# A change to a kernel

A Trainium2 kernel in raw Bass. Each change is traced through the code before it is run; then its result is given, and at the end why.

## The inputs

From the reference program:

~~~python
kernel_name = 'mk_flamingo_gated_d4_seqx_r8_9b8439'
~~~

The reference program's inputs, by name, type and shape:

~~~text
x: float32 [4, 256, 128]
ctx_1024: float32 [4, 256, 128]
g_xattn: float32 [4]
g_ffn: float32 [4]
L0_xattn_Wq: float32 [128, 128]
L0_xattn_bq: float32 [128]
L0_xattn_Wk: float32 [128, 128]
L0_xattn_bk: float32 [128]
L0_xattn_Wv: float32 [128, 128]
L0_xattn_bv: float32 [128]
L0_xattn_Er: float32 [256, 8]
L0_ffn_gate_w: float32 [2, 128]
L0_ffn_w1: float32 [2, 128, 512]
L0_ffn_b1: float32 [2, 512]
L0_ffn_w2: float32 [2, 512, 128]
L0_ffn_b2: float32 [2, 128]
L0_ffn_sw1: float32 [128, 512]
L0_ffn_sb1: float32 [512]
L0_ffn_sw2: float32 [512, 128]
L0_ffn_sb2: float32 [128]
L1_ffn_gate_w: float32 [6, 128]
L1_ffn_gate_b: float32 [6]
L1_ffn_ew1: float32 [6, 128, 128]
L1_ffn_ew2: float32 [6, 128, 128]
L1_ffn_ew3: float32 [6, 128, 128]
L1_ffn_fc1: float32 [128, 128]
L1_ffn_fc2: float32 [128, 128]
L1_ffn_fc3: float32 [128, 128]
L2_xattn_igate_kernel: float32 [384, 4]
L2_xattn_igate_bias: float32 [4]
L2_xattn_fgate_kernel: float32 [384, 4]
L2_xattn_fgate_bias: float32 [4]
L2_xattn_rms_scale: float32 [32]
L2_ffn_wg: float32 [8, 128]
L2_ffn_w1: float32 [8, 256, 128]
L2_ffn_w3: float32 [8, 256, 128]
L2_ffn_w2: float32 [8, 128, 256]
L3_xattn_W_Q: float32 [16, 128, 8]
L3_xattn_W_K: float32 [16, 128, 8]
L3_xattn_W_V: float32 [16, 128, 8]
L3_xattn_g_w: float32 [128, 128]
L3_xattn_g_b: float32 [128]
L3_xattn_out_w: float32 [128, 128]
L3_xattn_out_b: float32 [128]
L3_ffn_router_w: float32 [4, 128, 4]
L3_ffn_router_b: float32 [4, 4]
L3_ffn_ln_g: float32 [4, 4, 128]
L3_ffn_ln_b: float32 [4, 4, 128]
L3_ffn_w1: float32 [4, 4, 128, 512]
L3_ffn_b1: float32 [4, 4, 512]
L3_ffn_w2: float32 [4, 4, 512, 128]
L3_ffn_b2: float32 [4, 4, 128]
~~~

## The kernel

This version passes the check below. Parts that the changes do not touch are left out, as marked.

~~~python
from contextlib import ExitStack
import numpy as np
import concourse.bass as bass
from concourse import mybir
F32 = mybir.dt.float32
BF16 = mybir.dt.bfloat16
ALU = mybir.AluOpType
ACT = mybir.ActivationFunctionType
AX = mybir.AxisListType.X
P = 128
D = 128
S = 256
T = 4
HALF = T * P
NB = HALF // S
# ... lines 16 to 21 left out
E1, E2, E3, L3 = 6, 8, 4, 4
# ... lines 23 to 28 left out
SEGMENTS = [("att0", 0), ("att0", 1), ("ffn0", 0), ("ffn0", 1), ("att1", 0), ("ffn1", 0), ("att1", 1),
            ("ffn1", 1), ("att2", 0), ("att2", 1), ("ffn2", 0), ("ffn2", 1), ("att3", 0), ("att3", 1)]
SEGMENTS += [(f"moe{l}", hf) for l in range(L3) for hf in range(2)]
def steps_of(segments):
    special = {
        ("ffn0", 1): [("body1", "ffn0", 1), ("tail", "ffn0", 0), ("scores", "att1", 0), ("body2", "ffn0", 1)],
        ("att1", 0): [("body1", "att1", 0), ("body2", "att1", 0), ("tail", "att1", 0), ("head", "ffn1", 0),
                      ("tail", "ffn0", 1)],
# ... lines 37 to 42 stand in the diff
    out = [("head",) + segments[0]]
    for k, seg in enumerate(segments):
        before = segments[k - 1] if k else None
        after = segments[k + 1] if k + 1 < len(segments) else None
# ... lines 47 to 63 left out
    at, n = {}, 0
    for name, w in parts:
        at[name] = (n, w)
# ... lines 67 to 93 left out
        self.bank, self.filled, self.drained, self.free = bank, n, n, max(n - banks, 0)
def plan(steps):
    rings = {"a": [0, 1], "d": [2, 3], "s": [4, 5], "o": [6, 7]}
    count = {r: 0 for r in rings}
    turns = {}
# ... lines 99 to 102 left out
    for part, name, hf in steps:
# ... lines 104 to 174 left out
                use("o", "y", e)
    return turns
def body_experts(name, part):
# ... lines 178 to 183 stand in the diff
CHUNKS = {"ffn1": 1, "ffn2": I2}
FFN1_ORDER = (6, 0, 1, 2, 3, 4, 5)
def body_heads(part):
    return range(0, MH // 2) if part == "body1" else range(MH // 2, MH)
def build(nc, x_in, ctx_in, ctxT_in, small_in, w0_in, w1_in, w2_in, w3_in, out, segments=SEGMENTS):
    with ExitStack() as stack:
# ... lines 190 to 193 left out
        X = sb("X", [P, 2, T, D])
        XN = sb("XN", [P, 2, T, D])
        XT = sb("XT", [P, 2, HALF])
# ... lines 197 to 227 left out
        rt = sb("rt", [P, 2 * T * 64])
        lg = sb("lg", [P, T * 8])
        pr = sb("pr", [P, T * 8])
        combs = [sb(f"comb{hf}", [P, T * 8]) for hf in range(2)]
        rs4 = sb("rs4", [P, T * 2])
        csum = [sb(f"csum{hf}", [P, T]) for hf in range(2)]
        combT = rt[32:32 + E3, 0:HALF]
        ps = [stack.enter_context(nc.psum_tensor(f"bank{i}", [P, 512], F32)) for i in range(8)]
        def sm(name, rows=P):
            a, w = SMALL[name]
            return small[0:rows, a:a + w]
# ... lines 239 to 248 left out
        def few(name, cols):
            at, n = ROWS[name]
            return small[at:at + n, SMALL["rows"][0]:SMALL["rows"][0] + cols]
# ... lines 252 to 289 left out
        stage = {(k, hf): nc.dram_tensor(f"parts_{k}_{hf}", (3, P, HALF), BF16, kind="Internal").ap()
# ... lines 291 to 307 left out
        norm_done = [sem(f"norm_done{h}") for h in range(2)]
        var_ready = sem("var_ready")
        rstd_ready = sem("rstd_ready")
        act_filled, act_drained = sem("act_filled"), sem("act_drained")
        dve_filled, dve_drained = sem("dve_filled"), sem("dve_drained")
# ... lines 313 to 316 left out
        logits_ready = sem("logits_ready")
        weights_ready = sem("weights_ready")
# ... lines 319 to 328 left out
        comb_ready = sem("comb_ready")
        xe_ready = sem("xe_ready")
        step = sem("dve_step")
# ... lines 332 to 338 left out
        turns = plan(steps)
# ... lines 340 to 342 left out
        def _(sp):
# ... lines 344 to 381 left out
            sp.wait_ge(norm_done[1], NORM["att0"] + 1)
            for l in range(2):
                sp.dma_start(w3[l], w3_in[l]).then_inc(w3_loaded[l], 16)
            if "ffn2" in dev:
                for hf in range(2):
                    sp.wait_ge(norm_done[hf], NORM["ffn1"] + 1)
# ... lines 388 to 392 left out
            if "moe2" in dev:
                for l in range(L3 - 2):
                    for hf in range(2):
                        sp.wait_ge(norm_done[hf], NORM[f"moe{l}"] + 1)
                    sp.dma_start(w3[l], w3_in[l + 2]).then_inc(w3_loaded[l], 16)
            ov = out.rearrange("(h t p) d -> h p t d", h=2, p=P)
            for hf in range(2):
                sp.wait_ge(x_done[hf], 1)
                sp.dma_start(ov[hf], X[:, hf, :, :]).then_inc(out_stored, 16)
            sp.wait_ge(out_stored, 32)
        @block.gpsimd
        def _(pool):
# ... lines 405 to 411 left out
            def rsqrt(n):
                pool.wait_ge(var_ready, seen(var_ready))
# ... lines 414 to 416 left out
            for part, name, hf in steps:
                if (part, name, hf) in (("scores", "att1", 0), ("body1", "ffn1", 0)):
                    hq = int(name == "ffn1")
                    pool.wait_ge(ctx_loaded, 32)
                    pool.wait_ge(norm_done[hq], NORM["att1"])
                    for dl in range(H):
# ... lines 423 to 425 left out
                        pool.tensor_tensor(sprod[dl % 4][:, :, 0:w], XN[:, hq, :, HD * dl:D], CX[:, hq, :, 0:w],
                                           ALU.mult).then_inc(prod_ready, 1)
# ... lines 428 to 445 left out
        def _(act):
            seen = Tally()
            act.wait_ge(small_loaded, 16)
            act.activation(TG[:, :], sm("gates"), ACT.Tanh).then_inc(tanh_done, 1)
            def drain(turn, dst, func=ACT.Copy, **kw):
# ... lines 451 to 454 left out
                act.activation(dst, src, func, **kw).then_inc(act_drained, 1)
            def head_sqrt(hf):
                act.wait_ge(headvar_ready, hf + 1)
                act.activation(RS[:, 0:T * H], VE[:, 0:T * H], ACT.Sqrt).then_inc(headsqrt_ready, 1)
# ... lines 459 to 465 stand in the diff
                at = {k[2:]: v for k, v in turns.items() if k[:2] == (name, hf)}
                if part == "head":
                    if name == "att3":
                        drain(at["a", "v"], V3[hf])
                    drain(at["a", "xt"], XT[:, hf, :])
                    if name[:3] == "moe":
                        drain(at["a", "xh"], turned[:, hf, :])
                if name == "att0" and part == "body1":
                    for c in range(8):
                        turn = at["a", "rel", c]
                        act.wait_ge(act_filled, turn.filled)
                        act.activation(relO[:, :, 16 * c:16 * (c + 1)],
                                       BANK[turn.bank].rearrange("p (u c) -> p c u", c=NB * H), ACT.Copy)\
                           .then_inc(act_drained, 1)
                if name == "att0" and part == "body2":
                    for i in range(NB * H + 4):
                        if i < NB * H:
# ... lines 483 to 486 left out
                            act.activation(pr_[:, P:3 * P], BANK[turn.bank][:, P:3 * P], ACT.Exp,
                                           bias=negmax[:, i % 4, 1:2]).then_inc(score_drained, 1)
# ... lines 489 to 491 left out
                if name == "ffn0" and part[:4] == "body":
                    for k in ((0, 1) if part == "body1" else (2,)):
                        e = FFN0_ORDER[k]
                        for c in range(F0):
# ... lines 496 to 498 left out
                            drain(at["a", "h", e, c], hidden[:, k % 2, c, :], ACT.Relu,
                                  bias=sm("s0b1")[:, e * F0 + c:e * F0 + c + 1])
                        if k == 0:
                            for m in range(2):
                                drain(at["a", "masked", m], turned[:, m, :])
                if (part, name, hf) in (("body2", "ffn0", 1), ("scores", "att1", 1)):
                    sc1 = sc1_of[int(name == "att1")]
# ... lines 506 to 512 stand in the diff
                        if e not in body_experts(name, part):
                            continue
# ... lines 515 to 520 stand in the diff
                    act.wait_ge(astep, seen(astep))
                    act.activation(row[1], row[1], ACT.Exp, scale=-1.0).then_inc(astep, 1)
                    act.wait_ge(astep, seen(astep))
                    act.activation(row[1], row[1], ACT.Ln, bias=sm("ones", MH)[:, 0:1]).then_inc(flog_ready, 1)
                if name == "att2" and part[:4] == "body":
                    for h in body_heads(part):
                        act.wait_ge(dexp_in, seen(dexp_in))
                        act.activation(decay[h % 2], decay[h % 2], ACT.Exp).then_inc(dexp_ready, 1)
# ... lines 529 to 535 left out
                if name == "att3" and part[:4] == "body":
                    b = int(part == "body2")
                    for g in range(H // 4):
                        if (part, hf, 2 * g) == PROJECT_0:
                            drain(turns["att3", 0, "a", "yt"], turned[:, 0, :])
# ... lines 541 to 547 left out
                if name == "att3" and part == "tail" and hf == 1:
                    drain(at["a", "yt"], turned[:, hf, :])
                if name[:3] == "moe":
                    l = int(name[3])
                    if part == "head" and l == 0:
                        weights(name)
                    for e in body_experts(name, part):
# ... lines 555 to 561 stand in the diff
                if (part, name, hf) in (("body2", "ffn1", 1), ("body2", "att2", 0)):
                    act.wait_ge(emarg_ready, seen(emarg_ready))
                    act.activation(row[0], row[0], ACT.Exp, scale=-1.0).then_inc(em_ready, 1)
                before = (part, name, hf)
        @block.tensor
        def _(pe):
# ... lines 568 to 575 left out
            def turn_tiles(turn, src):
                b_ = bank(turn, act_drained)
# ... lines 578 to 580 left out
            def tokens(turn, lhsT, rhs, n, ring=(dve_drained, dve_filled)):
                b_ = bank(turn, ring[0])
                for t in range(T):
                    last = mm(b_[:, t * n:(t + 1) * n], lhsT[:, t * P:(t + 1) * P], rhs, start=True, stop=True)
                last.then_inc(ring[1], 1)
            def feats(turn, w, rhs, drained, filled):
                mm(bank(turn, drained), w, rhs, start=True, stop=True).then_inc(filled, 1)
            def inputs(name, hf, at):
                pe.wait_ge(norm_done[hf], NORM[name])
# ... lines 590 to 596 left out
                                  start=(first and t == 0 and c == 0), stop=(c == n - 1))
                if close:
                    last.then_inc(out_filled, 1)
            def ffn_weights(name):
# ... lines 601 to 606 stand in the diff
                turn_tiles(yt, y3)
                pe.wait_ge(act_drained, yt.drained)
                tokens(turns["att3", hf, "d", "proj"], turned[:, hf, :], sm("row"), D)
            def blocks_turned(turn, src, ring):
# ... lines 611 to 618 left out
            for part, name, hf in steps:
                at = {k[2:]: v for k, v in turns.items() if k[:2] == (name, hf)}
                if name == "att0" and part == "head":
                    inputs(name, hf, at)
                    pe.wait_ge(act_drained, at["a", "xt"].drained)
                    feats(at["d", "q"], sm("wq"), XT[:, hf, :], dve_drained, dve_filled)
                    pe.wait_ge(ctxT_loaded[hf], 16)
                    feats(at["d", "k"], sm("wk"), CT[:, hf, :], dve_drained, dve_filled)
                    tokens(at["d", "v"], CT[:, hf, :], sm("wv"), D)
                if name == "att0" and part == "body1":
# ... lines 629 to 631 left out
                    for c in range(16):
                        b_ = bank(at["d", "rel", c], dve_drained)
# ... lines 634 to 638 left out
                        if c % 2:
                            b_ = bank(at["a", "rel", c // 2], act_drained)
# ... lines 641 to 645 left out
                if name == "att0" and part == "body2":
                    pe.wait_ge(stacked_k[hf], 16 * len(RUNS_B))
                    pe.wait_ge(dve_drained, at["d", "rel", 15].drained)
                    pe.wait_ge(act_drained, at["a", "rel", 7].drained)
                    for i in range(NB * H + 6):
# ... lines 651 to 660 left out
                        if 2 <= i < NB * H + 2:
                            n = i - 2
                            pt = bank(at["d", "probs", n], dve_drained)
# ... lines 664 to 668 left out
                        if 3 <= i < NB * H + 3:
# ... lines 670 to 672 left out
                            if n == 0:
                                pe.wait_ge(dve_drained, at["d", "v"].drained)
                                pe.wait_ge(consts_done, 1)
                            if n % 8 == 0:
                                clear(turn, act_drained)
                            pe.wait_ge(dve_drained, at["d", "probs", n].drained)
# ... lines 679 to 730 left out
                if name in ("ffn1", "ffn2"):
                    E, C = EXPERTS[name], CHUNKS[name]
# ... lines 733 to 763 left out
                if name == "att2" and part[:4] == "body":
# ... lines 765 to 777 left out
                    def values(h, b):
                        turn = at["s", "outT", g]
                        if (h, b) == (2 * g, 0):
                            clear(turn, score_drained)
                        pe.wait_ge(dve_drained, at["d", "scores", h, b].drained)
                        c_ = cmat[b]
                        o_, c0 = BANK[turn.bank][64 * (h % 2):64 * (h % 2) + MD + 1, :], S * b
                        mm(o_[:, c0:c0 + S], V33[:, hf, 2 * b, h, :], c_[:, 0:S], start=False)
                        last = mm(o_[:, c0 + P:c0 + S], V33[:, hf, 2 * b + 1, h, :], c_[:, S:S + P], start=False, stop=True)
                        if (h, b) == (2 * g + 1, NB - 1):
                            last.then_inc(score_filled, 1)
# ... lines 789 to 806 left out
                if name == "att3" and part == "head":
                    feats(at["d", "k"], sm("rwk"), CT[:, hf, :], dve_drained, dve_filled)
                    feats(at["d", "ks"], sm("rwks"), CT[:, hf, :], dve_drained, dve_filled)
                    tokens(at["a", "v"], CT[:, hf, :], sm("rwv"), D, (act_drained, act_filled))
                    inputs(name, hf, at)
                    pe.wait_ge(act_drained, at["a", "xt"].drained)
                    feats(at["d", "q"], sm("rwq"), XT[:, hf, :], dve_drained, dve_filled)
                    feats(at["d", "qs"], sm("rwqs"), XT[:, hf, :], dve_drained, dve_filled)
                    tokens(at["d", "gate"], XT[:, hf, :], sm("rgw"), D)
                if name == "att3" and part[:4] == "body":
# ... lines 817 to 819 left out
                    def retained(b, p_):
# ... lines 821 to 823 left out
                        pe.wait_ge(dve_drained, at["d", "diag", b, p_].drained)
                        pe.wait_ge(act_drained, at["a", "off", b, p_ // 2].drained)
# ... lines 826 to 841 left out
                    for p_ in range(H // 2):
                        if (part, hf, p_) == PROJECT_0:
                            project(0)
                        if p_ % 2 == 0:
                            b_ = bank(at["a", "off", b, p_ // 2], act_drained)
# ... lines 847 to 851 left out
                        b_ = bank(at["d", "diag", b, p_], dve_drained)
# ... lines 853 to 867 left out
                if name[:3] == "moe":
                    l = int(name[3])
                    w_ = w3[l % 2]
                    wa = w_[:, 0:W3["w1"][1]].rearrange("p (e c f) -> p e c f", e=E3, c=F0)
                    wb = w_[:, W3["w2"][0]:].rearrange("p (e c d) -> p e c d", e=E3, c=F0)
                    def down(e):
                        second(at["o", "y", e], F0, lambda c: wb[:, e, c, :], e % 2, act_drained,
                               at["a", "h", e, F0 - 1].drained)
                    if part == "head":
# ... lines 877 to 890 stand in the diff
                            for t in range(T):
# ... lines 892 to 903 stand in the diff
            def settle(last):
                last.then_inc(step, 1)
                dve.wait_ge(step, seen(step))
            def rsqrt(last):
                last.then_inc(var_ready, 1)
# ... lines 909 to 922 left out
            def split(src, out_sem):
# ... lines 924 to 931 left out
                settle(dve.tensor_copy(part[:, 1, :], ftmp))
                dve.tensor_tensor(part[:, 2, :], ftmp, part[:, 1, :], ALU.subtract).then_inc(out_sem, 1)
            def bc(ap, shape, axis):
                return ap.unsqueeze(axis).broadcast_to(shape)
            def take(turn):
                dve.wait_ge(dve_filled, turn.filled)
                return BANK[turn.bank]
# ... lines 939 to 946 stand in the diff
                mine = bc(K, [P, T, E, E], 3)
                other = bc(K, [P, T, E, E], 2)
                low = bc(sm("low").rearrange("p (e f) -> p e f", e=8)[:, 0:E, 0:E], [P, T, E, E], 1)
                dve.tensor_tensor(gt, other, mine, ALU.is_gt)
# ... lines 951 to 970 stand in the diff
                                                ALU.mult, ALU.add)
            def distance_scores(hf, distances):
                sc1 = sc1_of[hf]
                if distances[0] == 0:
                    settle(dve.memset(sc1, NEG))
                for dl in distances:
                    dve.wait_ge(prod_ready, seen(prod_ready))
                    pb = sprod[dl % 4][:, :, 0:D - HD * dl].rearrange("p t (h e) -> p t h e", e=HD)
                    dve.tensor_reduce(sc1[:, :, dl:H, dl], pb, AX, ALU.add).then_inc(prod_used, 1)
                dve.wait_ge(prod_used, seen(prod_used, len(distances)))
            def mlstm_gates(stage, hf):
# ... lines 982 to 1000 left out
                else:
                    begin()
                    dve.tensor_tensor(row[0], row[0], row[3], ALU.add).then_inc(emarg_ready, 1)
                    dve.tensor_scalar(negrun[hf], row[3], -1.0, None, ALU.mult).then_inc(rows_ready, 1)
                    return
                last.then_inc(step, 1)
                seen(step)
            def mlstm_values(g, hf):
# ... lines 1009 to 1015 left out
                dve.tensor_tensor(mout[:, :, 2 * g:2 * g + 2, :], o_[:, :, :, 0:MD], bc(n_, [P, T, 2, MD], 3),
                                  ALU.mult).then_inc(out_drained, 1)
                dve.wait_ge(out_drained, turn.drained)
            def begin():
                dve.wait_ge(step, seen.last(step))
            def mlstm_norm(stage, hf):
# ... lines 1022 to 1030 left out
                elif stage == 2:
                    begin()
                    dve.tensor_scalar(VE[:, 0:T * MH], flat_n, 1.0 / MD, 1e-6, ALU.mult, ALU.add).then_inc(var_ready, 1)
# ... lines 1034 to 1045 left out
                last.then_inc(step, 1)
                seen(step)
            def retention_norm(stage, hf):
# ... lines 1049 to 1051 left out
                if stage == 0:
                    dve.wait_ge(out_drained, turns["att3", hf, "o", "out", 1, 1].drained)
# ... lines 1054 to 1084 left out
                last.then_inc(step, 1)
                seen(step)
            def projected(stage, hf):
                x, xn, xh = X[:, hf, :, :], XN[:, hf, :, :], XH[:, hf, :, :]
                turn = turns["att3", hf, "d", "proj"]
                if stage == 0:
                    dve.wait_ge(y3_ready, hf + 1)
                    dve.tensor_tensor(gates3[hf], take(turn).rearrange("p (t d) -> p t d", t=T),
                                      bc(sm("rob"), [P, T, D], 1), ALU.add).then_inc(dve_drained, 1)
                    return
                if stage == 1:
                    dve.wait_ge(dve_drained, turn.drained)
                    last = residual("att3", hf, gates3[hf])
                else:
                    begin()
                    last = norm_stage((stage - 2) % 4, *((x, xn) if stage < 6 else (xn, xh)))
                if stage in (4, 8):
                    last.then_inc(var_ready, 1)
                    return
                if stage == 9:
                    last.then_inc(norm_done[hf], 1)
# ... lines 1106 to 1111 stand in the diff
                        last = dve.bn_stats(st6[:, t, :], src[:, t, :])
                elif stage == 1:
                    for t in range(T):
                        last = dve.bn_aggr(mv[:, t, :], st6[:, t, :])
                elif stage == 2:
                    last = dve.tensor_scalar(VE[:, 0:T], mv[:, :, 1], 1e-5, None, ALU.add)
                else:
                    dve.wait_ge(rstd_ready, seen(rstd_ready))
                    for t in range(T):
                        last = dve.tensor_scalar(dst[:, t, :], src[:, t, :], mv[:, t, 0:1], RS[:, t:t + 1],
                                                 ALU.subtract, ALU.mult)
                return last
            for hf in range(2):
                dve.wait_ge(x_loaded[hf], 16)
                layernorm(X[:, hf, :, :], XN[:, hf, :, :]).then_inc(norm_done[hf], 1)
                if hf == 0:
# ... lines 1128 to 1132 left out
                    dve.tensor_tensor(erp[:, 2, :], erf[:, :], erp[:, 1, :], ALU.subtract).then_inc(er_parts, 1)
            dve.wait_ge(tanh_done, 1)
            for part, name, hf in steps:
                at = {k[2:]: v for k, v in turns.items() if k[:2] == (name, hf)}
                if name == "att0" and part == "head":
                    turn = at["d", "q"]
                    drained(dve.tensor_scalar(fval, take(turn), sm("bq"), HD ** -0.5, ALU.add, ALU.mult), turn)
                    split(fval, parts_ready)
                    turn = at["d", "k"]
                    drained(dve.tensor_scalar(fval, take(turn), sm("bk"), None, ALU.add), turn)
# ... lines 1143 to 1148 left out
                if name == "att0" and part == "body1":
                    if hf == 0:
                        dve.wait_ge(mask_loaded, 16)
                    for c in range(16):
                        turn = at["d", "rel", c]
                        dve.tensor_tensor(relD[:, :, 8 * c:8 * (c + 1)],
# ... lines 1155 to 1160 stand in the diff
                        turn = at["o", "out", g]
                        dve.wait_ge(out_filled, turn.filled)
                        o_ = BANK[turn.bank].rearrange("p (c t a e) -> p c t a e", c=2, t=2, a=4)
                        inv = sums[:, 0:16].rearrange("p (c t a) -> p c t a", c=2, t=2)
                        settle(dve.reciprocal(inv, o_[:, :, :, :, HD]))
# ... lines 1166 to 1171 left out
                    for i in range(NB * H + 2):
# ... lines 1173 to 1178 left out
                        if i >= 2:
                            turn = at["d", "probs", i - 2]
                            dve.tensor_copy(probsT[(i - 2) % 3], take(turn)[:, 0:3 * P]).then_inc(dve_drained, 1)
# ... lines 1182 to 1186 left out
                if name == "ffn0" and part == "head":
                    comb = combs[hf]
# ... lines 1189 to 1191 left out
                    drained(dve.tensor_tensor(comb[:, 0:T], b_[:, :, 0], lg[:, 0:T], ALU.is_ge), turn)
# ... lines 1193 to 1196 left out
                    dve.tensor_tensor(msk[hf][1], XN[:, hf, :, :], msk[hf][0], ALU.subtract).then_inc(masked_ready, 1)
# ... lines 1198 to 1203 left out
                if part == "scores":
# ... lines 1205 to 1210 left out
                    dve.tensor_tensor(sc1, sc1, bc(mx, [P, T, H, H], 3), ALU.subtract).then_inc(shifted1, 1)
# ... lines 1212 to 1215 left out
                if name == "att1" and part == "body1":
                    cx, sc1 = CX[:, hf, :, :], sc1_of[hf]
                    for dl in range(H):
# ... lines 1219 to 1221 left out
                        dve.tensor_tensor(prod1[dl % 3][:, :, 0:w].rearrange("p t (h e) -> p t h e", e=HD),
                                          cx[:, :, 0:w].rearrange("p t (h e) -> p t h e", e=HD),
                                          bc(sc1[:, :, dl:H, dl], [P, T, H - dl, HD], 3), ALU.mult).then_inc(av1_ready, 1)
# ... lines 1225 to 1229 left out
                if name in ("ffn1", "ffn2"):
                    E, C = EXPERTS[name], CHUNKS[name]
                    R = E1 if name == "ffn1" else E2
                    comb = combs[hf]
                if name in ("ffn1", "ffn2") and part == "head":
                    turn = at["d", "logits"]
                    K = lg[:, 0:T * R].rearrange("p (t e) -> p t e", t=T)
                    src = take(turn)[:, 0:T * R].rearrange("p (t e) -> p t e", t=T)
                    if name == "ffn1":
# ... lines 1239 to 1249 stand in the diff
                            u, g = at["d", "up", e, c], at["a", "gate", e, c]
                            k = e * C + c
                            b_ = take(u)
                            dve.wait_ge(act_drained, g.drained)
                            dve.tensor_tensor(hidden[:, e % 2, c, :], b_, gated[:, k % 2, :], ALU.mult)\
                               .then_inc(dve_drained, 1)
                    def gather(e):
# ... lines 1257 to 1262 left out
                        else:
                            for t in range(T):
# ... lines 1265 to 1267 left out
                                else:
                                    last = dve.scalar_tensor_tensor(acc[:, t, :], y[:, t, :], w, acc[:, t, :],
                                                                    ALU.mult, ALU.add)
                        last.then_inc(out_drained, 1)
                        dve.wait_ge(out_drained, turn.drained)
                    if (name, hf, part) == ("ffn1", 0, "body1"):
# ... lines 1274 to 1279 stand in the diff
                            mlstm_gates(2 * (e - 4), 0)
                            mlstm_gates(2 * (e - 4) + 1, 0)
                        if (name, hf, part) == ("ffn2", 0, "body1"):
# ... lines 1283 to 1292 left out
                if name == "att2" and part == "head":
                    turn = at["d", "gates"]
                    drained(dve.tensor_scalar(grow, take(turn)[0:64, :], sm("mgb", 64), None, ALU.add), turn)
# ... lines 1296 to 1300 left out
                if name == "att2" and part[:4] == "body":
# ... lines 1302 to 1318 left out
                    if part == "body2":
                        mlstm_values(0, hf)
                    for h in body_heads(part):
                        dve.wait_ge(dexp_ready, seen(dexp_ready))
                        d_ = decay[h % 2]
                        for b in range(NB):
# ... lines 1325 to 1330 stand in the diff
                                mlstm_gates(2 + NB * (h - 2) + b, 1)
                if name == "att3" and part == "head":
                    def xpos(w, ws, cos, sin):
                        shape = [P, NB, S]
                        turn = at["d", w]
                        drained(dve.tensor_tensor(fval.rearrange("p (b s) -> p b s", b=NB),
# ... lines 1337 to 1339 left out
                        drained(dve.tensor_tensor(ftmp.rearrange("p (b s) -> p b s", b=NB),
# ... lines 1341 to 1347 left out
                    dve.tensor_tensor(gates3[hf], take(turn).rearrange("p (t d) -> p t d", t=T),
                                      bc(sm("rgb"), [P, T, D], 1), ALU.add).then_inc(dve_drained, 1)
                    dve.wait_ge(dve_drained, turn.drained)
                    dve.engine_nop().then_inc(gate3_in, 1)
                if name == "att3" and part[:4] == "body":
# ... lines 1353 to 1360 left out
                    b = int(part == "body2")
                    for p_ in range(H // 2):
                        turn = at["d", "diag", b, p_]
# ... lines 1364 to 1369 stand in the diff
                            projected(0, 0)
                        if (part, hf) == PROJECT_0[0:2] and p_ >= PROJECT_0[2]:
                            k = p_ - PROJECT_0[2]
                            for stage in range(1 + 2 * k, min(3 + 2 * k, 10)):
                                projected(stage, 0)
                    collect(b, 0)
                    collect(b, 1)
                if name[:3] == "moe":
# ... lines 1378 to 1380 left out
                    comb, xe = combs[hf], xe_of[hf]
                    def expert_input(e):
# ... lines 1383 to 1385 left out
                        dve.tensor_scalar(xe[e % 2], turned[:, hf, :], sm("lng")[:, k:k + 1], sm("lnb")[:, k:k + 1],
                                          ALU.mult, ALU.add).then_inc(xe_ready, 1)
                if name[:3] == "moe" and part == "head":
                    dve.wait_ge(act_drained, at["a", "xh"].drained)
                    expert_input(0)
                    expert_input(1)
                    turn = at["d", "logits"]
                    K = lg[:, 0:T * E3].rearrange("p (t e) -> p t e", t=T)
# ... lines 1394 to 1401 stand in the diff
                if name[:3] == "moe" and part == "body1":
                    turn = at["d", "combT"]
                    drained(dve.tensor_copy(combT, take(turn)[0:E3, :]), turn)
                    turn = at["d", "bias"]
# ... lines 1406 to 1410 left out
                if name[:3] == "moe" and part[:4] == "body":
# ... lines 1412 to 1420 left out
                    for e in body_experts(name, part):
                        if (name, hf, e) == ("moe0", 0, 1):
                            for stage in range(8):
                                retention_norm(stage, 1)
                        if e + 2 < E3:
                            expert_input(e + 2)
                        if e:
                            gather(e - 1)
                    if part == "body2":
# ... lines 1430 to 1436 stand in the diff
                                projected(stage, 1)
                    elif name[:3] != "moe":
                        if name == "att2":
                            begin()
                        layernorm(X[:, hf, :, :], XN[:, hf, :, :]).then_inc(norm_done[hf], 1)
                    elif name != "moe3":
                        layernorm(znew, XH[:, hf, :, :]).then_inc(norm_done[hf], 1)
# ... lines 1444 to 1476 left out
        at, w = columns[name]
# ... lines 1478 to 1541 left out
~~~

## The check

Each version is built for the chip and then run in the instruction-level simulator with its race detector on. The run must end, and the outputs must be finite and agree with the reference within bounds. A version can fail by a data race, a semaphore race, a deadlock, NaN or inf, wrong values, a read of memory that it has not written, or a refusal by the build. The simulator fills memory that was never written with NaN and refuses most reads of bytes that still belong to an earlier tile.

## Change 1, to the kernel above

~~~diff
--- before.py
+++ after.py
@@ -37,6 +37,8 @@
         ("ffn1", 0): [("body1", "ffn1", 0), ("body2", "ffn1", 0), ("scores", "att1", 1)],
         ("att1", 1): [("body1", "att1", 1), ("body2", "att1", 1), ("tail", "att1", 1), ("head", "ffn1", 1),
                       ("tail", "ffn1", 0)],
+        ("att2", 1): [("body1", "att2", 1), ("body2", "att2", 1), ("tail", "att2", 0), ("head", "ffn2", 0)],
+        ("ffn2", 0): [("body1", "ffn2", 0), ("body2", "ffn2", 0), ("tail", "att2", 1), ("head", "ffn2", 1)],
         ("att3", 1): [("body1", "att3", 1), ("body2", "att3", 1), ("head", "moe0", 0)],
         ("moe0", 0): [("body1", "moe0", 0), ("tail", "att3", 1), ("body2", "moe0", 0), ("head", "moe0", 1)],
     }
@@ -178,6 +180,9 @@
     n = EXPERTS.get(name, E3)
     return {"body1": range(0, (n + 1) // 2), "body2": range((n + 1) // 2, n)}.get(part, range(0))
 DISTANCES = (range(1, 3), range(3, 5), range(5, 7), range(7, 9), range(9, 11), range(11, 13), range(13, H))
+NORM_BESIDE = {("body1", "att0", 1): ("att0", 0), ("body1", "ffn1", 1): ("ffn1", 0), ("body1", "att2", 0): ("ffn1", 1),
+               ("body2", "att2", 1): ("att2", 0), ("body2", "ffn2", 0): ("att2", 1),
+               ("body1", "ffn2", 1): ("ffn2", 0), ("body1", "att3", 0): ("ffn2", 1)}
 PROJECT_0 = ("body2", 1, 2)
 FFN0_ORDER = (2, 0, 1)
 EXPERTS = {"ffn1": E1 + 1, "ffn2": E2}
@@ -459,7 +464,7 @@
             def weights(name):
                 n = T * {"ffn1": E1, "ffn2": E2}.get(name, E3)
                 act.wait_ge(logits_ready, seen(logits_ready))
-                act.activation(pr[:, 0:n], lg[:, 0:n], ACT.Sigmoid if name == "ffn1" else ACT.Exp)\
+                act.activation(pr[:, 0:n], lg[:, 0:n], ACT.Sigmoid if name == "ffn1" else ACT.Tanh)\
                    .then_inc(weights_ready, 1)
             before = None
             for part, name, hf in steps:
@@ -506,7 +511,7 @@
                     act.wait_ge(shifted1, seen(shifted1))
                     act.activation(sc1, sc1, ACT.Exp, scale=HD ** -0.5).then_inc(expd1, 1)
                 if name in ("ffn1", "ffn2"):
-                    if part == "head":
+                    if (part, name) == ("head", "ffn1"):
                         weights(name)
                     chunks = [(e, c) for e in range(EXPERTS[name]) for c in range(CHUNKS[name])]
                     for k, (e, c) in enumerate(chunks):
@@ -515,6 +520,8 @@
                         if k >= 2:
                             act.wait_ge(dve_drained, at[("d", "up") + chunks[k - 2]].drained)
                         drain(at["a", "gate", e, c], gated[:, k % 2, :], ACT.Silu)
+                        if (name, k) == ("ffn2", 0):
+                            weights(name)
                 if name == "att2" and part == "head":
                     act.wait_ge(dve_drained, at["d", "gates"].drained)
                     act.activation(row[1], grow[32:32 + MH, :], ACT.Abs).then_inc(astep, 1)
@@ -555,7 +562,7 @@
                         for c in range(F0):
                             k = (l * E3 + e) * F0 + c
                             drain(at["a", "h", e, c], hidden[:, e % 2, c, :], ACT.Gelu, bias=sm("b1")[:, k:k + 1])
-                            if part == "body2" and e == 2 and c == 1 and before[0] == "head":
+                            if part == "body2" and e == 2 and c == 3 and before[0] == "head":
                                 weights(before[1])
                     if (part, name, hf) == ("body1", "moe0", 0):
                         head_sqrt(1)
@@ -601,6 +608,10 @@
                 cols, w_ = (W1, w1) if name == "ffn1" else (W2, w2)
                 return [w_[:, cols[k][0]:cols[k][0] + cols[k][1]]
                         .rearrange("p (e c f) -> p e c f", e=EXPERTS[name], c=CHUNKS[name]) for k in ("w1", "w3", "w2")]
+            def moe_logits(name, hf):
+                l = int(name[3])
+                pe.wait_ge(act_drained, turns[name, hf, "a", "xt"].drained)
+                tokens(turns[name, hf, "d", "logits"], XT[:, hf, :], sm("g3w")[:, l * E3:(l + 1) * E3], E3)
             def project(hf):
                 yt = turns["att3", hf, "a", "yt"]
                 pe.wait_ge(y3_ready, seen(y3_ready))
@@ -877,14 +888,19 @@
                         pe.wait_ge(norm_done[hf], NORM[name])
                         turn_tiles(at["a", "xt"], XN[:, hf, :, :] if l == 0 else Z[l % 2][hf])
                         turn_tiles(at["a", "xh"], XH[:, hf, :, :])
-                        pe.wait_ge(act_drained, at["a", "xt"].drained)
-                        tokens(at["d", "logits"], XT[:, hf, :], sm("g3w")[:, l * E3:(l + 1) * E3], E3)
+                        if l == 0:
+                            moe_logits(name, hf)
                     if part == "body1" and hf == 0:
                         pe.wait_ge(w3_loaded[l % 2], 16 * (l // 2 + 1))
                     for e in body_experts(name, part):
                         pe.wait_ge(xe_ready, seen(xe_ready))
                         for c in range(F0):
                             feats(at["a", "h", e, c], wa[:, e, c, :], xe_of[hf][e % 2], act_drained, act_filled)
+                            if part == "body2" and (e, c) == (2, 0) and before[0] == "head":
+                                moe_logits(*before[1:])
+                            if (e, c) == (1, 1):
+                                pe.wait_ge(dve_drained, at["d", "combT"].drained)
+                                tokens(at["d", "bias"], combT, few("b2", L3 * D)[:, l * D:(l + 1) * D], D)
                         if e == 0:
                             b_ = bank(at["d", "combT"], dve_drained)
                             pe.wait_ge(comb_ready, seen(comb_ready))
@@ -892,12 +908,11 @@
                                 last = mm(b_[0:E3, t * P:(t + 1) * P], combs[hf][:, t * E3:(t + 1) * E3], ident,
                                           start=True, stop=True)
                             last.then_inc(dve_filled, 1)
-                            pe.wait_ge(dve_drained, at["d", "combT"].drained)
-                            tokens(at["d", "bias"], combT, few("b2", L3 * D)[:, l * D:(l + 1) * D], D)
                         else:
                             down(e - 1)
                     if part == "body2":
                         down(E3 - 1)
+                before = (part, name, hf)
         @block.vector
         def _(dve):
             seen = Tally()
@@ -939,8 +954,8 @@
             def drained(last, turn):
                 last.then_inc(dve_drained, 1)
                 dve.wait_ge(dve_drained, turn.drained)
-            def top2(comb, E, keys, vals, eps):
-                K = keys.rearrange("p (t e) -> p t e", t=T)
+            def beaten(comb, E):
+                K = lg[:, 0:T * E].rearrange("p (t e) -> p t e", t=T)
                 n = T * E * E
                 gt = rt[:, 0:n].rearrange("p (t e f) -> p t e f", t=T, e=E)
                 eq = rt[:, T * 64:T * 64 + n].rearrange("p (t e f) -> p t e f", t=T, e=E)
@@ -951,20 +966,32 @@
                 settle(dve.tensor_tensor(eq, other, mine, ALU.is_equal))
                 settle(dve.tensor_tensor(eq, eq, low, ALU.mult))
                 settle(dve.tensor_tensor(gt, gt, eq, ALU.add))
+                settle(dve.tensor_reduce(comb[:, 0:T * E].rearrange("p (t e) -> p t e", t=T), gt, AX, ALU.add))
+            def top2_of_sigmoids(comb, E):
+                beaten(comb, E)
                 C = comb[:, 0:T * E].rearrange("p (t e) -> p t e", t=T)
-                settle(dve.tensor_reduce(C, gt, AX, ALU.add))
                 dve.wait_ge(weights_ready, seen(weights_ready))
-                settle(dve.scalar_tensor_tensor(comb[:, 0:T * E], comb[:, 0:T * E], 1.5, vals, ALU.is_lt, ALU.mult))
+                settle(dve.scalar_tensor_tensor(comb[:, 0:T * E], comb[:, 0:T * E], 1.5, pr[:, 0:T * E], ALU.is_lt, ALU.mult))
                 settle(dve.tensor_reduce(rs4[:, 0:T], C, AX, ALU.add))
-                if eps:
-                    settle(dve.tensor_scalar(rs4[:, 0:T], rs4[:, 0:T], eps, None, ALU.add))
+                settle(dve.tensor_scalar(rs4[:, 0:T], rs4[:, 0:T], 1e-8, None, ALU.add))
                 settle(dve.reciprocal(rs4[:, T:2 * T], rs4[:, 0:T]))
-                return dve.tensor_tensor(C, C, bc(rs4[:, T:2 * T], [P, T, E], 2), ALU.mult)
-            def softmax_keys(E):
-                K = lg[:, 0:T * E].rearrange("p (t e) -> p t e", t=T)
+                settle(dve.tensor_tensor(C, C, bc(rs4[:, T:2 * T], [P, T, E], 2), ALU.mult))
+            def top2_of_softmax(comb, E):
+                n = T * E
+                K = lg[:, 0:n].rearrange("p (t e) -> p t e", t=T)
                 settle(dve.tensor_reduce(rs4[:, 0:T], K, AX, ALU.max))
+                settle(dve.tensor_tensor(K, K, bc(rs4[:, 0:T], [P, T, E], 2), ALU.subtract))
+                beaten(comb, E)
+                settle(dve.tensor_scalar(comb[:, 0:n], comb[:, 0:n], 1.5, None, ALU.is_lt))
+                settle(dve.tensor_tensor(rt[:, 0:n], comb[:, 0:n], lg[:, 0:n], ALU.mult))
+                settle(dve.tensor_reduce(rs4[:, 0:T], rt[:, 0:n].rearrange("p (t e) -> p t e", t=T), AX, ALU.add))
+                settle(dve.tensor_scalar(rs4[:, 0:T], rs4[:, 0:T], 0.5, None, ALU.mult))
                 dve.tensor_tensor(K, K, bc(rs4[:, 0:T], [P, T, E], 2), ALU.subtract).then_inc(logits_ready, 1)
-                dve.wait_ge(logits_ready, seen(logits_ready))
+            def softmax_weights(comb, E):
+                n = T * E
+                dve.wait_ge(weights_ready, seen(weights_ready))
+                settle(dve.tensor_scalar(pr[:, 0:n], pr[:, 0:n], 0.5, 0.5, ALU.mult, ALU.add))
+                return dve.tensor_tensor(comb[:, 0:n], comb[:, 0:n], pr[:, 0:n], ALU.mult)
             def residual(name, hf, src, tiles=slice(0, T)):
                 g = GATE[name]
                 return dve.scalar_tensor_tensor(X[:, hf, tiles, :], src, TG[:, g:g + 1], X[:, hf, tiles, :],
@@ -1106,6 +1133,20 @@
                     return
                 last.then_inc(step, 1)
                 seen(step)
+            def norm_beside(stage, *work):
+                if work not in NORM_BESIDE:
+                    return
+                h2 = NORM_BESIDE[work][1]
+                if stage:
+                    begin()
+                last = norm_stage(stage, X[:, h2, :, :], XN[:, h2, :, :])
+                if stage == 2:
+                    last.then_inc(var_ready, 1)
+                elif stage == 3:
+                    last.then_inc(norm_done[h2], 1)
+                else:
+                    last.then_inc(step, 1)
+                    seen(step)
             def norm_stage(stage, src, dst):
                 if stage == 0:
                     for t in range(T):
@@ -1155,6 +1196,8 @@
                                           take(turn).rearrange("p (u c) -> p c u", c=64),
                                           bc(addmask[:, 8 * c:8 * (c + 1)], [P, 64, 8], 1), ALU.add)\
                            .then_inc(dve_drained, 1)
+                        if c % 4 == 3:
+                            norm_beside(c // 4, part, name, hf)
                 if name == "att0" and part == "body2":
                     def finish(g):
                         b, g2 = divmod(g, 2)
@@ -1239,11 +1282,11 @@
                         dve.tensor_tensor(K, src, bc(sm("g1b"), [P, T, R], 1), ALU.add).then_inc(dve_drained, 1)
                         dve.wait_ge(dve_drained, turn.drained)
                         dve.tensor_scalar(K, K, 17.0, -87.0, ALU.min, ALU.max).then_inc(logits_ready, 1)
-                        dve.wait_ge(logits_ready, seen(logits_ready))
+                        dve.wait_ge(logits_ready, hf + 1)
+                        top2_of_sigmoids(comb, R)
                     else:
                         drained(dve.tensor_copy(K, src), turn)
-                        softmax_keys(R)
-                    settle(top2(comb, R, lg[:, 0:T * R], pr[:, 0:T * R], 1e-8 if name == "ffn1" else 0))
+                        top2_of_softmax(comb, R)
                 if name in ("ffn1", "ffn2") and part[:4] == "body":
                     def product(e):
                         for c in range(C):
@@ -1274,6 +1317,10 @@
                         distance_scores(1, range(0, 1))
                     for e in body_experts(name, part):
                         product(e)
+                        if (name, e) == ("ffn2", 0):
+                            settle(softmax_weights(comb, R))
+                        if e % 4 < 4 and E - 4 >= 4 * (part == "body2"):
+                            norm_beside(e % 4, part, name, hf)
                         if (name, hf) == ("ffn1", 0):
                             distance_scores(1, DISTANCES[e])
                         if (name, hf, part) == ("ffn1", 1, "body2"):
@@ -1325,6 +1372,7 @@
                             turn = at["d", "scores", h, b]
                             dve.scalar_tensor_tensor(cmat[b], take(turn)[:, 0:3 * P], MD ** -0.5, d_[:, b, :],
                                                      ALU.mult, ALU.mult).then_inc(dve_drained, 1)
+                            norm_beside(NB * (h % 2) + b, part, name, hf)
                             if (hf, part) == (1, "body1"):
                                 mlstm_norm(2 + NB * h + b, 0)
                             if (hf, part) == (0, "body2"):
@@ -1364,6 +1412,8 @@
                         dve.tensor_tensor(diag[p_ % 2].rearrange("p a b i -> p (a b) i"),
                                           take(turn).rearrange("p (a i) -> p a i", a=4),
                                           bc(sm("keep"), [P, 4, P], 1), ALU.mult).then_inc(dve_drained, 1)
+                        if p_ % 2:
+                            norm_beside(p_ // 2, part, name, hf)
                         if (hf, part) == (1, "body1"):
                             retention_norm(p_, 0)
                         if (part, hf, p_ + 1) == PROJECT_0:
@@ -1394,8 +1444,8 @@
                     src = take(turn)[:, 0:T * E3].rearrange("p (t e) -> p t e", t=T)
                     rb = bc(sm("g3b")[:, l * E3:(l + 1) * E3], [P, T, E3], 1)
                     drained(dve.tensor_tensor(K, src, rb, ALU.add), turn)
-                    softmax_keys(E3)
-                    top2(comb, E3, lg[:, 0:T * E3], pr[:, 0:T * E3], 0).then_inc(comb_ready, 1)
+                    top2_of_softmax(comb, E3)
+                    softmax_weights(comb, E3).then_inc(comb_ready, 1)
                     dve.wait_ge(comb_ready, seen(comb_ready))
                     C = comb[:, 0:T * E3].rearrange("p (t e) -> p t e", t=T)
                     settle(dve.tensor_reduce(csum[hf][:, :], C, AX, ALU.add))
@@ -1430,7 +1480,7 @@
                         gather(E3 - 1)
                         if l == L3 - 1:
                             residual(name, hf, znew).then_inc(x_done[hf], 1)
-                if part == "tail":
+                if part == "tail" and (name, hf) not in NORM_BESIDE.values():
                     if name == "att3":
                         if hf == 1:
                             for stage in range(10):
~~~

### Trace

1. The hunks in order.
 - Step lists: `att2`/1 and `ffn2`/0 become special.
 - New table `NORM_BESIDE`, seven entries.
 - ACT: `weights` uses Tanh instead of Exp (`lg` to `pr`). For ffn2 it moves from head to after gate chunk 0. For moe it moves from c == 1 to c == 3.
 - PE: `moe_logits` is split out of the head for l > 0. The `bias` product moves to (e, c) = (1, 1). `before` is recorded.
 - DVE: `top2` becomes `beaten`, `top2_of_sigmoids`, `top2_of_softmax` and `softmax_weights`, touching `lg`, `rt`, `rs4`, `pr`, `comb`, `logits_ready`, `weights_ready`.
 - DVE: `norm_beside` runs layernorm stages in the att0, ffn, att2 and att3 bodies (`st6`, `mv`, `VE`, `RS`, `XN`, `step`, `var_ready`, `norm_done`).
 - The tail skips those norms.

2. Does each body run stages 0 to 3 exactly once?
 - att0: c = 3, 7, 11, 15 gives c // 4 = 0..3.
 - ffn: `body_experts` for ffn1 body1 is range(0, 4), since (7+1)//2 = 4. ffn2 has 0..3 and 4..7, so e % 4 is 0..3. The test `E - 4 >= 4 * (part == "body2")` is 4 >= 4 for ffn2, true.
 - att2: `NB*(h%2)+b` with NB = 512/256 = 2 gives 0..3 for heads 0, 1 and for 2, 3 (MH taken as 4, from the neighbouring `2 + NB * h + b`).
 - att3: `p_ // 2` at odd p_ gives 0..3 for eight pairs.
 The keys are (part, name, hf), the argument order of `*work`. One norm per entry.

3. Is the rsqrt handshake intact? Stage 2 increments `var_ready`; stage 3 executes `dve.wait_ge(rstd_ready, seen(rstd_ready))`. The Pool loop still visits the steps, and its rsqrt calls are on left-out lines. The number of layernorms is unchanged. Those in the bodies stay ordered against the multi-head norms: the att2/0 mLSTM norm runs in body1 of att2/1 and the layernorm in body2, with the tail listed after. For att2/1 the mLSTM norm is in ffn2/0 body1 and the layernorm in body2. Pool waiting early at a tail costs nothing unless later Pool work feeds DVE before stage 3. The printed products for ffn1/0 come before, and `prod_used` for them comes from earlier DVE code. No cycle appears.

4. Stage 0 omits `begin()`. Can `bn_stats` read X before the residual landed? For att2/0 the last norm stage is in body1 of att2/1, with an increment of `step` not waited for. Before stage 0 in body2 come `mlstm_values(0, hf)`, which ends in `dve.wait_ge(out_drained, turn.drained)` on a DVE instruction issued after the residual, and the score products. The Trainium skill has ScalarE, VectorE and GpSimdE queues as strict FIFO, and the passing `beaten` body already lets `settle` on `eq` stand for the earlier unsettled `gt`. Closed for att2/0. For att2/1, residual stages lie in lines 1283 to 1292, and `gather` waits on `out_drained` too; whether it follows the last norm stage is on left-out lines. This stays the least visible access.
 In the other five cases residuals end a body2, inside a `settle`.

5. Stages 1 and 2 call `begin()`, which waits for `seen.last(step)`; stages 0 and 1 do `then_inc(step, 1); seen(step)`. So `st6` and `mv` are landed before they are read. Stage 3 waits for Pool, which waited for `VE`. `XN` overwritten in stage 3: its PE readers produced transposes long drained through ACT and logits already consumed by DVE. Closed.

6. Arithmetic of the softmax. With top keys k1 >= k2 and d = k1 - k2: K minus max gives 0 and -d. The masked sum is -d, halved -d/2. K minus that is d/2 for the first and -d/2 for the second. `Tanh`, then 0.5·t + 0.5, gives sigmoid(d) and sigmoid(-d), which equals exp normalised over two. Unselected entries are multiplied by a 0 mask. `rt[:, 0:n]` is rewritten only after `beaten` settled. Values agree.

7. Semaphores of the weights. ACT's `seen(logits_ready)` counts ffn1/0, ffn1/1, ffn2/0, and so on; DVE increments in that order. `dve.wait_ge(logits_ready, hf + 1)` waits for 1 and 2, right as ffn1 is first among the printed increments. For ffn2, DVE runs `product(0)`, then waits `weights_ready`; ACT drains gate chunk 0, then runs `weights`, whose logits were increased in the head. `product(0)` may need gate chunks beyond 0; ACT passes `weights` without needing them. `gather(0)` at e = 1 finds `comb` settled. `lg` and `pr` are not rewritten before the next head. Closed.

8. Moe bias. DVE at body1 drains combT, then waits for `bias`. PE issues combT after e = 0, then h(1,0) and h(1,1), then bias. h(1,*) needs xe 1, made in the head by `expert_input(1)`, and ACT drains. Nothing there needs DVE past bias. `combT` lies in `rt[32:36]`, rewritten by `beaten` only in a later head, after DVE took the bias. Ring d order stays combT, bias.

9. Moe logits at l > 0. Taking moe0/1: body1, head moe1/0, body2. PE head turns xt and xh; body2 waits xe 2, made at e = 0 of body1, issues h(2,0), then `moe_logits(*before[1:])`. DVE sits in the head at `take`. ACT drains xt, xh, h(2,0) to h(2,3), then `weights`, whose logits need only h(2,0) issued. DVE gets `weights_ready` and proceeds to gather. PE meanwhile runs h(2,1..3) against ACT alone. Ring order a: xt, xh, h; ring d: logits after bias. Both match the step order. For moe0/0 `before` is a tail, and head moe0/1 has l = 0, so its logits and weights are immediate. PE's `before` is assigned after the first step and read only in moe.

10. `c == 3` requires F0 of at least 4; F0 is on left-out lines. A 512-wide hidden layer for D = 128 would give 4, and nothing printed contradicts it. If it were smaller, DVE would wait for ever on `weights_ready`.

11. Operands: DVE and ACT touch SBUF only in the new instructions, and the bias and logits shapes are unchanged. New tensors: none.

12. Forecast: the change should pass. The riskiest access is stage 0 of `norm_beside` in ffn2/0 body2 reading X without `begin()`, covered by the `out_drained` wait in `gather` if it follows the norm stages as expected. The next risk is a Pool order on unseen lines.

Verdict before the run: it passes the check (chance of passing: 77 in 100).

### Result

The version failed with a data race.

~~~text
RaceCondition: Single-core race (core 0)
READ(X) without proper synchronization with prior op WRITE(X) which is DVE instruction #748, but this READ is only synchronized with DVE instructions through #747.
Prior Instruction I-6712 : DVE TensorScalarPtr wait:S[dve_step]>=124 out=[dt.float32@X_set+512:[[1024, 128], [1, 512]]] in=[dt.float32@arena_set+8192:[[12288, 128], [1, 512]], dt.float32@TG_set+2:[[8, 128], [1, 1]], dt.float32@X_set+512:[[1024, 128], [1, 512]]] op0=AluOpType.mult reverse0=False op1=AluOpType.add reverse1=False apply_transpose=False is_tensor_scalar_addr=False is_scalar_tensor_tensor=True is_tensor_tensor_scan=False negate_second_output=False  update:S[dve_step]++1
Current Instruction I-6719 : DVE BNStats out=[dt.float32@st6_set:[[24, 128], [1, 6]]] in=[dt.float32@X_set+512:[[1024, 128], [1, 128]]] 
~~~

## Trying a fix

The message reports that `BNStats` into `st6` reads `X_set+512`, the half 1 rows, while DVE #748 writes them; the read is ordered only through #747. #748 is a gated `residual` over all four tiles which waits for `dve_step` 124 and raises it to 125. `begin()` and `last.then_inc(step, 1)` in the norm stages give that shape, so it is likely the last att2/1 stage, called in body1 of ffn2/0. Stage 0 of `norm_beside` skips `begin()` through `if stage:`, whereas the tail called it for att2 before `layernorm`. `product(4)` only increments `dve_drained`, and queue order does not land the write. The repair needs a wait on the latest `step` before stage 0. An unconditional `begin()` supplies it and covers att2/0, the same slip, too.

~~~diff
--- before.py
+++ after.py
@@ -1138,6 +1138,5 @@
                     return
                 h2 = NORM_BESIDE[work][1]
-                if stage:
-                    begin()
+                begin()
                 last = norm_stage(stage, X[:, h2, :, :], XN[:, h2, :, :])
                 if stage == 2:
~~~

`begin()` waits for `seen.last(step)`, which counts the increment of the residual, 125 here, so `bn_stats` follows the landed write. The awaited increments belong to DVE instructions already issued, so no deadlock or changed count should arise, and the other five residuals needed no extra wait in the old tail. What remains is a second fault that this race hid, in the Pool order or in the moved weights and moe logits; those looked closed on the printed lines. Chance of passing: 85 in 100.

The patched version passed the check.

The run confirms that `begin()` before stage 0 orders the read; the patched version was not run on a chip. It cures the fault and keeps the change. The layer, att2/1, rests on left-out lines. `product(4)` does not only increment `dve_drained`: it also has `dve.wait_ge(act_drained, g.drained)`. For att2/0, `mlstm_values(0, hf)` already waits on `out_drained`, so the wait there is extra order, not a proven slip.

## Why change 1 failed

The deciding rule is the checker's, in its message: the order of one engine's queue does not cover a write and a later read. Before the change the tail's `if name == "att2":` / `begin()` protected the read. The Trainium skill's VectorE page agrees that the DRAIN gives no such safety, but measured one intervening DVE operation as enough. `product(4)` probably supplies one, so harm on a chip is unclear.

The trace in hindsight. Step 4 reached the right line and left it open: "This stays the least visible access." Step 12 then assumed cover from the `out_drained` wait in `gather`, "if it follows the norm stages as expected". No quoted line put a wait that covers the residual between it and the read.

The trace never consulted the wait in the printed tail, which suggests that this residual's increment could still be unwaited when the norm began. The change moves the norm away from that wait and leaves stage 0 without one.

Step 5 closed stages 1 and 2 correctly. Step 4's cover for att2/0 rests on the printed `out_drained` wait in `mlstm_values`, and no run contradicts it. The Pool ordering raised in steps 3 and 12 is not changed by the repair, and the patched version, which has that order, passed.

To carry over. When work is moved out of a block that began with a wait such as `begin()`, check that its first read still comes after a wait that covers the last write of its source. A wait on that write's own increment does so, and so does, for a compute write, one on a later compute instruction of the same engine. An increment that is only counted by `seen` orders nothing.
